# A change to a kernel

A Trainium2 kernel in Tile. Each change is traced through the code before it is run; then its result is given, and at the end why.

## The kernel

This version passes the check below.

~~~python
from contextlib import ExitStack
import concourse.bass as bass
import concourse.tile as tile
from concourse import mybir
from concourse._compat import with_exitstack
from concourse.masks import make_identity
F32 = mybir.dt.float32
U8 = mybir.dt.uint8
AF = mybir.ActivationFunctionType
ALU = mybir.AluOpType
AX = mybir.AxisListType
PSUM = bass.MemoryType.PSUM
HEADS = 16
HD = 8
NQ = 4
HQ = HEADS // NQ
G = 4
AHEAD = 3
LEAD = 2
TOPK = 2
LN_EPS = 1e-5
GATE_EPS = 1e-8
@with_exitstack
def tile_gated_xattn_moe(
    ctx: ExitStack,
    tc: tile.TileContext,
    x: bass.AP,
    context: bass.AP,
    mask: bass.AP,
    g_xattn: bass.AP,
    g_ffn: bass.AP,
    Wq: bass.AP,
    Wk: bass.AP,
    Wv: bass.AP,
    Wo: bass.AP,
    Wg: bass.AP,
    W11: bass.AP,
    W12: bass.AP,
    W2: bass.AP,
    out: bass.AP,
):
    nc = tc.nc
    B, S, D = x.shape
    M, CD = context.shape[1:]
    E, _, I = W11.shape
    P = 128
    NG = B // G
    NC = I // P
    T = G * S
    scale = HD**-0.5
    const = ctx.enter_context(tc.tile_pool(name="const", bufs=1))
    wts = ctx.enter_context(tc.tile_pool(name="wts", bufs=1))
    keep = ctx.enter_context(tc.tile_pool(name="keep", bufs=1))
    xs = [keep.tile([P, G, D], F32, tag=f"x{g}", name=f"x{g}") for g in range(NG)]
    cpool = ctx.enter_context(tc.tile_pool(name="cpool", bufs=AHEAD + 1))
    cs = {}
    def load_x(g):
        nc.sync.dma_start(out=xs[g], in_=x[G * g : G * g + G].rearrange("b t d -> t b d"))
    def load_c(g):
        if g >= NG:
            return
        cs[g] = cpool.tile([M, G, CD], F32, tag="c", name=f"c{g}")
        nc.sync.dma_start(
            out=cs[g], in_=context[G * g : G * g + G].rearrange("b j d -> j b d")
        )
    mask_u8 = const.tile([B, M], U8, name="mask_u8")
    mbc_u8 = const.tile([P, B, M], U8, name="mbc_u8")
    gates = const.tile([P, 2], F32, name="gates")
    wq = wts.tile([D, D], F32, name="wq")
    wk = wts.tile([CD, D], F32, name="wk")
    wv = wts.tile([CD, D], F32, name="wv")
    wo_in = wts.tile([D, D], F32, name="wo_in")
    wg = wts.tile([D, E], F32, name="wg")
    w11 = wts.tile([D, E, I], F32, name="w11")
    w12 = wts.tile([D, E, I], F32, name="w12")
    w2 = wts.tile([P, E, NC, D], F32, name="w2")
    load_x(0)
    load_c(0)
    nc.scalar.dma_start(out=mask_u8, in_=mask)
    nc.scalar.dma_start(out=mbc_u8, in_=mask.partition_broadcast(P))
    nc.scalar.dma_start(out=wq, in_=Wq)
    nc.scalar.dma_start(out=wk, in_=Wk)
    nc.scalar.dma_start(out=wv, in_=Wv)
    nc.scalar.dma_start(out=wo_in, in_=Wo)
    nc.scalar.dma_start(out=wg, in_=Wg)
    nc.scalar.dma_start(out=gates[:, 0:1], in_=g_xattn.partition_broadcast(P))
    nc.scalar.dma_start(out=gates[:, 1:2], in_=g_ffn.partition_broadcast(P))
    for g in range(1, NG):
        load_x(g)
        if g < AHEAD:
            load_c(g)
    nc.sync.dma_start(out=w11, in_=W11.rearrange("e h i -> h e i"))
    nc.sync.dma_start(out=w12, in_=W12.rearrange("e h i -> h e i"))
    nc.sync.dma_start(out=w2, in_=W2.rearrange("e (c p) h -> p e c h", p=P))
    ident = const.tile([P, P], F32, name="ident")
    make_identity(nc, ident)
    neg_half = const.tile([P, G], F32, name="neg_half")
    nc.gpsimd.memset(neg_half, -0.5)
    blk = const.tile([P, NQ, HQ], F32, name="blk")
    nc.gpsimd.memset(blk, 1.0)
    nc.gpsimd.affine_select(
        blk, blk, pattern=[[-32, NQ], [-HD, HQ]], compare_op=ALU.is_ge, fill=0.0,
        base=0, channel_multiplier=1,
    )
    nc.gpsimd.affine_select(
        blk, blk, pattern=[[32, NQ], [HD, HQ]], compare_op=ALU.is_ge, fill=0.0,
        base=HD - 1, channel_multiplier=-1,
    )
    hm = const.tile([P, HQ], F32, name="hm")
    nc.vector.tensor_reduce(hm, blk.rearrange("p q h -> p h q"), AX.X, ALU.add)
    before = const.tile([M, M], F32, name="before")
    nc.gpsimd.memset(before, 1.0)
    nc.gpsimd.affine_select(
        before, before, pattern=[[1, M]], compare_op=ALU.is_gt, fill=0.0,
        base=0, channel_multiplier=-1,
    )
    lower = const.tile([P, E, E], F32, name="lower")
    nc.gpsimd.memset(lower, 1.0)
    nc.gpsimd.affine_select(
        lower, lower, pattern=[[1, E], [-1, E]], compare_op=ALU.is_gt, fill=0.0,
        base=0, channel_multiplier=0,
    )
    tg = const.tile([P, 2], F32, name="tg")
    nc.scalar.activation(tg, gates, AF.Tanh)
    wo = wts.tile([D, D], F32, name="wo")
    nc.vector.tensor_scalar_mul(wo, wo_in, tg[:, 0:1])
    inv64 = const.tile([B, M], F32, name="inv64")
    nc.vector.tensor_scalar(inv64, mask_u8, -1.0, 1.0, ALU.mult, ALU.add)
    none64 = const.tile([B, 1], F32, name="none64")
    nc.vector.tensor_reduce(none64, inv64, AX.X, ALU.min)
    keep64 = const.tile([B, M], F32, name="keep64")
    nc.vector.tensor_scalar(keep64, mask_u8, none64, None, ALU.max)
    keepT = const.tile([M, B], F32, name="keepT")
    firstT = const.tile([M, B], F32, name="firstT")
    with tc.tile_pool(name="ps_m", bufs=1, space=PSUM) as ps_m:
        pk = ps_m.tile([M, B], F32, name="pk")
        nc.tensor.transpose(pk, keep64, ident[:B, :B])
        nc.vector.tensor_copy(keepT, pk)
        pb = ps_m.tile([M, B], F32, name="pb")
        nc.tensor.matmul(pb, before, keepT, start=True, stop=True)
        nc.vector.scalar_tensor_tensor(
            firstT, pb, 0.0, keepT, op0=ALU.is_equal, op1=ALU.mult
        )
    xT2 = keep.tile([P, NG, T], F32, name="xT2")
    wt = keep.tile([P, NG, G, E], F32, name="wt")
    with ExitStack() as ph:
        s2 = ph.enter_context(tc.tile_pool(name="s2", bufs=2))
        s3 = ph.enter_context(tc.tile_pool(name="s3", bufs=4))
        ps_sc = ph.enter_context(tc.tile_pool(name="ps_sc", bufs=2, space=PSUM))
        ps_t = ph.enter_context(tc.tile_pool(name="ps_t", bufs=2, space=PSUM))
        ps_x = ph.enter_context(tc.tile_pool(name="ps_x", bufs=2, space=PSUM))
        def normalised(src, n):
            st = s2.tile([P, G, 6], F32, tag="st", name=f"st_{n}")
            mv = s2.tile([P, G, 2], F32, tag="mv", name=f"mv_{n}")
            for b in range(G):
                nc.vector.bn_stats(st[:, b, :], src[:, b, :])
                nc.vector.bn_aggr(mv[:, b, :], st[:, b, :])
            ve = s2.tile([P, G], F32, tag="ve", name=f"ve_{n}")
            nc.gpsimd.tensor_scalar_add(ve, mv[:, :, 1], LN_EPS)
            rs = s2.tile([P, G], F32, tag="rs", name=f"rs_{n}")
            nc.gpsimd.tensor_tensor(rs, ve, neg_half, ALU.pow)
            xn = s2.tile([P, G, D], F32, tag="xn", name=f"xn_{n}")
            for b in range(G):
                nc.vector.tensor_scalar(
                    xn[:, b, :], src[:, b, :], mv[:, b, 0:1], rs[:, b : b + 1],
                    ALU.subtract, ALU.mult,
                )
            return xn
        def transposed(src, n):
            pt = ps_x.tile([P, T], F32, tag="px", name=f"pt_{n}")
            for b in range(G):
                nc.tensor.transpose(pt[:, b * S : (b + 1) * S], src[:, b, :], ident)
            return pt
        class Group:
            pass
        def prologue(gr, g):
            b0 = G * g
            load_c(g + AHEAD)
            xn = normalised(xs[g], f"a{g}")
            inv = s2.tile([P, G, M], F32, tag="inv", name=f"inv_{g}")
            nc.gpsimd.tensor_scalar(
                inv, mbc_u8[:, b0 : b0 + G, :], -1.0, 1.0, ALU.mult, ALU.add
            )
            none = s2.tile([P, G], F32, tag="none", name=f"none_{g}")
            nc.vector.tensor_reduce(none, inv, AX.X, ALU.min)
            gr.esc = s2.tile([P, G], F32, tag="esc", name=f"esc_{g}")
            nc.gpsimd.tensor_scalar(gr.esc, none, -scale, scale, ALU.mult, ALU.add)
            sel = s2.tile([M, G, M], F32, tag="sel", name=f"sel_{g}")
            dia = s2.tile([M, G, M], F32, tag="dia", name=f"dia_{g}")
            col = [M, G, M]
            nc.gpsimd.tensor_tensor(
                sel, inv[:M], none[:M].unsqueeze(2).to_broadcast(col), ALU.subtract
            )
            nc.gpsimd.tensor_tensor(
                sel, sel, firstT[:, b0 : b0 + G].unsqueeze(2).to_broadcast(col), ALU.mult
            )
            nc.gpsimd.tensor_tensor(
                dia,
                ident[:M, :M].unsqueeze(1).to_broadcast(col),
                keepT[:, b0 : b0 + G].unsqueeze(2).to_broadcast(col),
                ALU.mult,
            )
            nc.gpsimd.tensor_tensor(sel, sel, dia, ALU.add)
            yield
            pc = ps_x.tile([CD, G, M], F32, tag="px", name=f"pc_{g}")
            for b in range(G):
                nc.tensor.matmul(
                    pc[:, b, :], cs[g][:, b, :], sel[:, b, :], start=True, stop=True
                )
            cT = s2.tile([CD, G, M], F32, tag="cT", name=f"cT_{g}")
            nc.scalar.copy(cT, pc)
            pt = transposed(xn, f"a{g}")
            xT = s2.tile([P, T], F32, tag="xT", name=f"xT_{g}")
            nc.vector.tensor_copy(xT, pt)
            yield
            pk = ps_x.tile([P, G, M], F32, tag="px", name=f"pk_{g}")
            nc.tensor.matmul(pk, wk, cT, start=True, stop=True)
            kT = s2.tile([P, G, M], F32, tag="kT", name=f"kT_{g}")
            nc.scalar.copy(kT, pk)
            gr.kb = s2.tile([P, G, HQ, M], F32, tag="kb", name=f"kb_{g}")
            for b in range(G):
                nc.gpsimd.tensor_tensor(
                    gr.kb[:, b],
                    kT[:, b, :].unsqueeze(1).to_broadcast([P, HQ, M]),
                    hm.unsqueeze(2).to_broadcast([P, HQ, M]),
                    ALU.mult,
                )
            pq = ps_x.tile([P, T], F32, tag="px", name=f"pq_{g}")
            nc.tensor.matmul(pq, wq, xT, start=True, stop=True)
            gr.qT = s2.tile([P, T], F32, tag="qT", name=f"qT_{g}")
            nc.scalar.copy(gr.qT, pq)
            yield
            pv = ps_x.tile([M, G, D], F32, tag="px", name=f"pv_{g}")
            gr.va = s2.tile([M, G, HEADS, 32], F32, tag="va", name=f"va_{g}")
            for b in range(G):
                nc.tensor.matmul(pv[:, b, :], cT[:, b, :], wv, start=True, stop=True)
            for b in range(G):
                kc = keepT[:, b0 + b : b0 + b + 1]
                nc.vector.tensor_scalar_mul(
                    gr.va[:, b, :, 0:HD],
                    pv[:, b, :].rearrange("j (h d) -> j h d", d=HD),
                    kc,
                )
                nc.gpsimd.tensor_copy(
                    gr.va[:, b, :, HD:32],
                    kc.unsqueeze(1).to_broadcast([M, HEADS, 32 - HD]),
                )
            gr.ao = s2.tile([P, G, D], F32, tag="ao", name=f"ao_{g}")
        def weights(gr, g, b, f):
            n = f"{g}_{b}_{f}"
            sc = ps_sc.tile([P, 2, 512], F32, tag="sc", name=f"sc_{n}")
            for qq in range(2):
                r = slice(32 * (2 * f + qq), 32 * (2 * f + qq) + 32)
                nc.tensor.matmul(
                    sc[:, qq, : HQ * M],
                    gr.qT[r, b * S : (b + 1) * S],
                    gr.kb[r, b],
                    start=True,
                    stop=True,
                )
            sv = sc[:, :, : HQ * M].rearrange("p q (h j) -> p q h j", j=M)
            mx = s3.tile([P, 2, HQ], F32, tag="mx", name=f"mx_{n}")
            nc.vector.tensor_reduce(mx, sv, AX.X, ALU.max)
            pe = s3.tile([P, 2 * HQ, M], F32, tag="pe", name=f"pe_{n}")
            nc.vector.tensor_tensor(
                pe.rearrange("p (q h) j -> p q h j", q=2),
                sv,
                mx.unsqueeze(3).to_broadcast([P, 2, HQ, M]),
                ALU.subtract,
            )
            nc.scalar.activation(pe, pe, AF.Exp, scale=gr.esc[:, b : b + 1])
            return pe
        def turn(pe, pT, f, n):
            for qq in range(2):
                tp = ps_t.tile([M, HQ, S], F32, tag="tp", name=f"tp_{n}_{f}_{qq}")
                for h in range(HQ):
                    nc.tensor.transpose(tp[:, h, :], pe[:, HQ * qq + h, :], ident)
                h0 = HQ * (2 * f + qq)
                nc.scalar.copy(pT[:, h0 : h0 + HQ, :], tp)
        def mix(gr, b, pT, n):
            po = ps_x.tile([P, HQ, S], F32, tag="px", name=f"po_{n}")
            for h in range(HQ):
                for q in range(NQ):
                    nc.tensor.matmul(
                        po[32 * q : 32 * q + 32, h, :],
                        gr.va[:, b, HQ * q + h, :],
                        pT[:, HQ * q + h, :],
                        start=True,
                        stop=True,
                    )
            oT = s2.tile([P, HQ, S], F32, tag="oT", name=f"oT_{n}")
            nc.scalar.copy(oT, po)
            return oT
        def divide(gr, b, oT, n):
            pb = ps_x.tile([P, HQ, NQ, 32], F32, tag="px", name=f"pb_{n}")
            for h in range(HQ):
                nc.tensor.transpose(pb[:, h], oT[:, h, :], ident)
            rz = s2.tile([P, HQ, NQ, 1], F32, tag="rz", name=f"rz_{n}")
            nc.vector.reciprocal(rz, pb[:, :, :, HD : HD + 1])
            nc.vector.tensor_tensor(
                gr.ao[:, b, :].rearrange("p (q h d) -> p h q d", q=NQ, d=HD),
                pb[:, :, :, 0:HD],
                rz.to_broadcast([P, HQ, NQ, HD]),
                ALU.mult,
            )
        def epilogue(gr, g):
            pa = transposed(gr.ao, f"o{g}")
            aT = s2.tile([P, T], F32, tag="aT", name=f"aT_{g}")
            nc.scalar.copy(aT, pa)
            yield
            py = ps_x.tile([P, G, D], F32, tag="px", name=f"py_{g}")
            for b in range(G):
                nc.tensor.matmul(
                    py[:, b, :], aT[:, b * S : (b + 1) * S], wo, start=True, stop=True
                )
            nc.vector.tensor_tensor(xs[g], xs[g], py, ALU.add)
            xn = normalised(xs[g], f"f{g}")
            yield
            pt = transposed(xn, f"f{g}")
            nc.vector.tensor_copy(xT2[:, g, :], pt)
            yield
            pg = ps_x.tile([P, G, E], F32, tag="px", name=f"pg_{g}")
            for b in range(G):
                nc.tensor.matmul(
                    pg[:, b, :], xT2[:, g, b * S : (b + 1) * S], wg, start=True, stop=True
                )
            ge = [P, G, E]
            gm = s2.tile([P, G, 1], F32, tag="gm", name=f"gm_{g}")
            nc.vector.tensor_reduce(gm, pg, AX.X, ALU.max)
            gp = s2.tile(ge, F32, tag="gp", name=f"gp_{g}")
            nc.vector.tensor_tensor(gp, pg, gm.to_broadcast(ge), ALU.subtract)
            nc.scalar.activation(gp, gp, AF.Exp)
            gs = s2.tile([P, G, 1], F32, tag="gs", name=f"gs_{g}")
            nc.vector.tensor_reduce(gs, gp, AX.X, ALU.add)
            nc.vector.reciprocal(gs, gs)
            nc.vector.tensor_tensor(gp, gp, gs.to_broadcast(ge), ALU.mult)
            gee = [P, G, E, E]
            mine = gp.unsqueeze(3).to_broadcast(gee)
            others = gp.unsqueeze(2).to_broadcast(gee)
            ahead = s2.tile(gee, F32, tag="ahead", name=f"ahead_{g}")
            ties = s2.tile(gee, F32, tag="ties", name=f"ties_{g}")
            nc.vector.tensor_tensor(ahead, others, mine, ALU.is_gt)
            nc.vector.tensor_tensor(ties, others, mine, ALU.is_equal)
            nc.gpsimd.tensor_tensor(
                ties, ties, lower.unsqueeze(1).to_broadcast(gee), ALU.mult
            )
            nc.gpsimd.tensor_tensor(ahead, ahead, ties, ALU.add)
            rank = s2.tile(ge, F32, tag="rank", name=f"rank_{g}")
            nc.vector.tensor_reduce(rank, ahead, AX.X, ALU.add)
            nc.vector.scalar_tensor_tensor(
                gp, rank, float(TOPK), gp, op0=ALU.is_lt, op1=ALU.mult
            )
            gt = s2.tile([P, G, 1], F32, tag="gt", name=f"gt_{g}")
            nc.vector.tensor_reduce(gt, gp, AX.X, ALU.add)
            nc.vector.tensor_scalar_add(gt, gt, GATE_EPS)
            nc.vector.reciprocal(gt, gt)
            nc.vector.tensor_scalar_mul(gt, gt, tg[:, 1:2])
            nc.vector.tensor_tensor(wt[:, g], gp, gt.to_broadcast(ge), ALU.mult)
        units = [(g, b, f) for g in range(NG) for b in range(G) for f in range(2)]
        groups = [Group() for _ in range(NG)]
        for _ in prologue(groups[0], 0):
            pass
        steps = [prologue(groups[1], 1)] if NG > 1 else []
        pes, pTs, oTs = {}, {}, {}
        for i in range(len(units) + LEAD + 2):
            if i < len(units):
                g, b, f = units[i]
                pes[i] = weights(groups[g], g, b, f)
            if 0 <= i - LEAD - 2 and units[i - LEAD - 2][2] == 1:
                g, b, f = units[i - LEAD - 2]
                divide(groups[g], b, oTs.pop((g, b)), f"{g}_{b}")
                if b == G - 1:
                    steps.append(epilogue(groups[g], g))
                    if g + 2 < NG:
                        steps.append(prologue(groups[g + 2], g + 2))
            if 0 <= i - LEAD - 1 < len(units) and units[i - LEAD - 1][2] == 1:
                g, b, f = units[i - LEAD - 1]
                oTs[g, b] = mix(groups[g], b, pTs.pop((g, b)), f"{g}_{b}")
            if 0 <= i - LEAD < len(units):
                g, b, f = units[i - LEAD]
                if f == 0:
                    pTs[g, b] = s2.tile([M, HEADS, S], F32, tag="pT", name=f"pT_{g}_{b}")
                turn(pes.pop(i - LEAD), pTs[g, b], f, f"{g}_{b}")
            steps = [s for s in steps if next(s, s) is not s]
        for s in steps:
            for _ in s:
                pass
    with ExitStack() as ph:
        hp = ph.enter_context(tc.tile_pool(name="hp", bufs=3))
        ps_g = ph.enter_context(tc.tile_pool(name="ps_g", bufs=2, space=PSUM))
        ps_v = ph.enter_context(tc.tile_pool(name="ps_v", bufs=2, space=PSUM))
        ps_o = ph.enter_context(tc.tile_pool(name="ps_o", bufs=3, space=PSUM))
        def up(g, e):
            hT = hp.tile([P, NC, T], F32, tag="hT", name=f"hT_{g}_{e}")
            for c in range(NC):
                cc = slice(c * P, (c + 1) * P)
                pg = ps_g.tile([P, T], F32, tag="pg", name=f"pg_{g}_{e}_{c}")
                nc.tensor.matmul(pg, w11[:, e, cc], xT2[:, g, :], start=True, stop=True)
                pv = ps_v.tile([P, T], F32, tag="pv", name=f"pv_{g}_{e}_{c}")
                nc.tensor.matmul(pv, w12[:, e, cc], xT2[:, g, :], start=True, stop=True)
                sg = hp.tile([P, T], F32, tag="sg", name=f"sg_{g}_{e}_{c}")
                nc.scalar.activation(sg, pg, AF.Silu)
                nc.vector.tensor_tensor(hT[:, c, :], sg, pv, ALU.mult)
            return hT
        def down(g, e, hT):
            po = ps_o.tile([P, G, D], F32, tag="po", name=f"po_{g}_{e}")
            for b in range(G):
                for c in range(NC):
                    nc.tensor.matmul(
                        po[:, b, :], hT[:, c, b * S : (b + 1) * S], w2[:, e, c, :],
                        start=(c == 0), stop=(c == NC - 1),
                    )
            for b in range(G):
                nc.vector.scalar_tensor_tensor(
                    xs[g][:, b, :], po[:, b, :], wt[:, g, b, e : e + 1], xs[g][:, b, :],
                    op0=ALU.mult, op1=ALU.add,
                )
            if e == E - 1:
                nc.sync.dma_start(
                    out=out[G * g : G * g + G].rearrange("b t d -> t b d"), in_=xs[g]
                )
        pending = None
        for g in range(NG):
            for e in range(E):
                hT = up(g, e)
                if pending is not None:
                    down(*pending)
                pending = (g, e, hT)
        down(*pending)
_INS = [
    "x", "ctx_768", "mask_BxS2_bf1", "g_xattn", "g_ffn",
    "L0_xattn_Wq", "L0_xattn_Wk", "L0_xattn_Wv", "L0_xattn_Wo",
    "L0_ffn_Wg", "L0_ffn_W11", "L0_ffn_W12", "L0_ffn_W2",
]
def kernel(**inputs):
    import numpy as _np
    import concourse.bacc as _bacc
    import concourse.tile as _tile
    from concourse import mybir as _mybir
    from concourse.bass_utils import run_bass_kernel_spmd as _run
    nc = _bacc.Bacc("TRN2", target_bir_lowering=False, num_devices=1)
    arrays, args = {}, []
    for name in _INS:
        a = _np.ascontiguousarray(inputs[name])
        arrays[f"in_{name}_dram"] = a
        args.append(
            nc.dram_tensor(
                f"in_{name}_dram", a.shape, _mybir.dt.from_np(a.dtype), kind="ExternalInput"
            ).ap()
        )
    shape = _np.shape(inputs["x"])
    args.append(nc.dram_tensor("out_0_dram", shape, F32, kind="ExternalOutput").ap())
    with _tile.TileContext(nc) as tc:
        tile_gated_xattn_moe(tc, *args)
    r = _run(nc, [arrays], core_ids=[0])
    return r.results[0]["out_0_dram"]
~~~

## The check

Each version is built for the chip and then run in the instruction-level simulator with its race detector on. The run must end, and the outputs must be finite and agree with the reference within bounds. A version can fail by a data race, a semaphore race, a deadlock, NaN or inf, wrong values, a read of memory that it has not written, or a refusal by the build. The simulator fills memory that was never written with NaN and refuses most reads of bytes that still belong to an earlier tile. Tile gives a tile its slot at its first write; tiles of one tag take their slots in the order in which the code first writes them, while other ready work may be reordered; a deadlock over slots is found when the kernel is built.

## Change 1, to the kernel above

~~~diff
--- before.py
+++ after.py
@@ -6,6 +6,7 @@
 from concourse.masks import make_identity
 F32 = mybir.dt.float32
 U8 = mybir.dt.uint8
+I32 = mybir.dt.int32
 AF = mybir.ActivationFunctionType
 ALU = mybir.AluOpType
 AX = mybir.AxisListType
@@ -18,6 +19,8 @@
 AHEAD = 3
 LEAD = 2
 TOPK = 2
+RW = 132
+PAST = 1 << 20
 LN_EPS = 1e-5
 GATE_EPS = 1e-8
 @with_exitstack
@@ -45,9 +48,15 @@
     E, _, I = W11.shape
     P = 128
     NG = B // G
+    NT_ALL = B * S // P
     NC = I // P
     T = G * S
     scale = HD**-0.5
+    NTOK = B * S
+    CAP = NTOK + P
+    NT = (TOPK * NTOK + E * (P - 1)) // P
+    xg = tc.dram_tile([E * CAP, RW], F32, name="xg")
+    yb = tc.dram_tile([TOPK * NTOK, D], F32, name="yb")
     const = ctx.enter_context(tc.tile_pool(name="const", bufs=1))
     wts = ctx.enter_context(tc.tile_pool(name="wts", bufs=1))
     keep = ctx.enter_context(tc.tile_pool(name="keep", bufs=1))
@@ -71,9 +80,6 @@
     wv = wts.tile([CD, D], F32, name="wv")
     wo_in = wts.tile([D, D], F32, name="wo_in")
     wg = wts.tile([D, E], F32, name="wg")
-    w11 = wts.tile([D, E, I], F32, name="w11")
-    w12 = wts.tile([D, E, I], F32, name="w12")
-    w2 = wts.tile([P, E, NC, D], F32, name="w2")
     load_x(0)
     load_c(0)
     nc.scalar.dma_start(out=mask_u8, in_=mask)
@@ -89,9 +95,6 @@
         load_x(g)
         if g < AHEAD:
             load_c(g)
-    nc.sync.dma_start(out=w11, in_=W11.rearrange("e h i -> h e i"))
-    nc.sync.dma_start(out=w12, in_=W12.rearrange("e h i -> h e i"))
-    nc.sync.dma_start(out=w2, in_=W2.rearrange("e (c p) h -> p e c h", p=P))
     ident = const.tile([P, P], F32, name="ident")
     make_identity(nc, ident)
     neg_half = const.tile([P, G], F32, name="neg_half")
@@ -120,6 +123,20 @@
         lower, lower, pattern=[[1, E], [-1, E]], compare_op=ALU.is_gt, fill=0.0,
         base=0, channel_multiplier=0,
     )
+    earlier = const.tile([P, P], F32, name="earlier")
+    nc.gpsimd.memset(earlier, 1.0)
+    nc.gpsimd.affine_select(
+        earlier, earlier, pattern=[[1, P]], compare_op=ALU.is_gt, fill=0.0,
+        base=0, channel_multiplier=-1,
+    )
+    ones = const.tile([P, P], F32, name="ones")
+    nc.gpsimd.memset(ones, 1.0)
+    region = const.tile([P, E], F32, name="region")
+    nc.gpsimd.iota(region, [[CAP, E]], base=0, channel_multiplier=0,
+                   allow_small_or_imprecise_dtypes=True)
+    empty = const.tile([P, RW], F32, name="empty")
+    nc.gpsimd.memset(empty[:, :D], 0.0)
+    nc.gpsimd.iota(empty[:, D:].bitcast(I32), [[0, RW - D]], base=PAST, channel_multiplier=0)
     tg = const.tile([P, 2], F32, name="tg")
     nc.scalar.activation(tg, gates, AF.Tanh)
     wo = wts.tile([D, D], F32, name="wo")
@@ -141,15 +158,16 @@
         nc.vector.scalar_tensor_tensor(
             firstT, pb, 0.0, keepT, op0=ALU.is_equal, op1=ALU.mult
         )
-    xT2 = keep.tile([P, NG, T], F32, name="xT2")
-    wt = keep.tile([P, NG, G, E], F32, name="wt")
+    wt = keep.tile([P, NG, G, TOPK], F32, name="wt")
+    run = keep.tile([P, NT_ALL + 1, E], F32, name="run")
+    nc.gpsimd.memset(run[:, 0], 0.0)
     with ExitStack() as ph:
         s2 = ph.enter_context(tc.tile_pool(name="s2", bufs=2))
         s3 = ph.enter_context(tc.tile_pool(name="s3", bufs=4))
         ps_sc = ph.enter_context(tc.tile_pool(name="ps_sc", bufs=2, space=PSUM))
         ps_t = ph.enter_context(tc.tile_pool(name="ps_t", bufs=2, space=PSUM))
         ps_x = ph.enter_context(tc.tile_pool(name="ps_x", bufs=2, space=PSUM))
-        def normalised(src, n):
+        def normalised(src, n, dst=None):
             st = s2.tile([P, G, 6], F32, tag="st", name=f"st_{n}")
             mv = s2.tile([P, G, 2], F32, tag="mv", name=f"mv_{n}")
             for b in range(G):
@@ -159,7 +177,9 @@
             nc.gpsimd.tensor_scalar_add(ve, mv[:, :, 1], LN_EPS)
             rs = s2.tile([P, G], F32, tag="rs", name=f"rs_{n}")
             nc.gpsimd.tensor_tensor(rs, ve, neg_half, ALU.pow)
-            xn = s2.tile([P, G, D], F32, tag="xn", name=f"xn_{n}")
+            xn = dst
+            if dst is None:
+                xn = s2.tile([P, G, D], F32, tag="xn", name=f"xn_{n}")
             for b in range(G):
                 nc.vector.tensor_scalar(
                     xn[:, b, :], src[:, b, :], mv[:, b, 0:1], rs[:, b : b + 1],
@@ -171,6 +191,10 @@
             for b in range(G):
                 nc.tensor.transpose(pt[:, b * S : (b + 1) * S], src[:, b, :], ident)
             return pt
+        def apart(i, group):
+            i = getattr(i, "ins", i)
+            tc.declare_no_dep(i, group=group, reason="rows of their own")
+            tc.add_to_no_dep_group(group, i)
         class Group:
             pass
         def prologue(gr, g):
@@ -314,15 +338,24 @@
                     py[:, b, :], aT[:, b * S : (b + 1) * S], wo, start=True, stop=True
                 )
             nc.vector.tensor_tensor(xs[g], xs[g], py, ALU.add)
-            xn = normalised(xs[g], f"f{g}")
+            rows = s2.tile([P, G, TOPK, RW], F32, tag="rows", name=f"rows_{g}")
+            xn = rows[:, :, 0, :D]
+            normalised(xs[g], f"f{g}", xn)
+            nc.gpsimd.tensor_copy(rows[:, :, 1, :D], xn)
+            for k in range(TOPK):
+                nc.gpsimd.iota(
+                    rows[:, :, k, D:].bitcast(I32), [[S, G], [0, RW - D]],
+                    base=k * NTOK + g * T, channel_multiplier=1,
+                )
             yield
             pt = transposed(xn, f"f{g}")
-            nc.vector.tensor_copy(xT2[:, g, :], pt)
+            xT2 = s2.tile([P, T], F32, tag="xT2", name=f"xT2_{g}")
+            nc.vector.tensor_copy(xT2, pt)
             yield
             pg = ps_x.tile([P, G, E], F32, tag="px", name=f"pg_{g}")
             for b in range(G):
                 nc.tensor.matmul(
-                    pg[:, b, :], xT2[:, g, b * S : (b + 1) * S], wg, start=True, stop=True
+                    pg[:, b, :], xT2[:, b * S : (b + 1) * S], wg, start=True, stop=True
                 )
             ge = [P, G, E]
             gm = s2.tile([P, G, 1], F32, tag="gm", name=f"gm_{g}")
@@ -347,15 +380,54 @@
             nc.gpsimd.tensor_tensor(ahead, ahead, ties, ALU.add)
             rank = s2.tile(ge, F32, tag="rank", name=f"rank_{g}")
             nc.vector.tensor_reduce(rank, ahead, AX.X, ALU.add)
-            nc.vector.scalar_tensor_tensor(
-                gp, rank, float(TOPK), gp, op0=ALU.is_lt, op1=ALU.mult
-            )
-            gt = s2.tile([P, G, 1], F32, tag="gt", name=f"gt_{g}")
-            nc.vector.tensor_reduce(gt, gp, AX.X, ALU.add)
-            nc.vector.tensor_scalar_add(gt, gt, GATE_EPS)
+            took = s2.tile([P, TOPK, G, E], F32, tag="took", name=f"took_{g}")
+            both = s2.tile(ge, F32, tag="both", name=f"both_{g}")
+            for k in range(TOPK):
+                nc.gpsimd.tensor_scalar(took[:, k], rank, float(k), None, ALU.is_equal)
+            nc.gpsimd.tensor_tensor(both, took[:, 0], took[:, 1], ALU.add)
+            for b in range(G):
+                i = g * G + b
+                nc.gpsimd.tensor_tensor(run[:, i + 1], run[:, i], both[:, b], ALU.add)
+            gk = s2.tile([P, TOPK, G, E], F32, tag="gk", name=f"gk_{g}")
+            nc.gpsimd.tensor_tensor(
+                gk, took, gp.unsqueeze(1).to_broadcast([P, TOPK, G, E]), ALU.mult
+            )
+            wk_ = s2.tile([P, TOPK, G], F32, tag="wk_", name=f"wk_{g}")
+            nc.vector.tensor_reduce(wk_, gk, AX.X, ALU.add)
+            gt = s2.tile([P, G], F32, tag="gt", name=f"gt_{g}")
+            nc.gpsimd.tensor_tensor(gt, wk_[:, 0], wk_[:, 1], ALU.add)
+            nc.gpsimd.tensor_scalar_add(gt, gt, GATE_EPS)
             nc.vector.reciprocal(gt, gt)
-            nc.vector.tensor_scalar_mul(gt, gt, tg[:, 1:2])
-            nc.vector.tensor_tensor(wt[:, g], gp, gt.to_broadcast(ge), ALU.mult)
+            nc.gpsimd.tensor_scalar_mul(gt, gt, tg[:, 1:2])
+            nc.gpsimd.tensor_tensor(
+                wt[:, g].rearrange("p b k -> p k b"), wk_,
+                gt.unsqueeze(1).to_broadcast([P, TOPK, G]), ALU.mult,
+            )
+            yield
+            pp = ps_x.tile(ge, F32, tag="px", name=f"pp_{g}")
+            nc.tensor.matmul(pp, earlier, both, start=True, stop=False)
+            nc.tensor.matmul(pp, ones, run[:, g * G : (g + 1) * G], start=False, stop=True)
+            place = s2.tile(ge, F32, tag="place", name=f"place_{g}")
+            nc.vector.tensor_tensor(
+                place, pp, region.unsqueeze(1).to_broadcast(ge), ALU.add
+            )
+            at = s2.tile([P, TOPK, G, E], F32, tag="at", name=f"at_{g}")
+            nc.gpsimd.tensor_tensor(
+                at, took, place.unsqueeze(1).to_broadcast([P, TOPK, G, E]), ALU.mult
+            )
+            to = s2.tile([P, TOPK, G], F32, tag="to", name=f"to_{g}")
+            nc.vector.tensor_reduce(to, at, AX.X, ALU.add)
+            dest = s2.tile([P, TOPK, G], I32, tag="dest", name=f"dest_{g}")
+            nc.gpsimd.tensor_copy(dest, to)
+            for b in range(G):
+                for k in range(TOPK):
+                    i = nc.gpsimd.indirect_dma_start(
+                        out=xg[:, :],
+                        out_offset=bass.IndirectOffsetOnAxis(ap=dest[:, k, b : b + 1], axis=0),
+                        in_=rows[:, b, k, :],
+                        in_offset=None,
+                    )
+                    apart(i, "dispatch")
         units = [(g, b, f) for g in range(NG) for b in range(G) for f in range(2)]
         groups = [Group() for _ in range(NG)]
         for _ in prologue(groups[0], 0):
@@ -385,48 +457,145 @@
         for s in steps:
             for _ in s:
                 pass
+    tab = const.tile([P, 2, NT], I32, name="tab")
+    ends = const.tile([P, E], I32, name="ends")
     with ExitStack() as ph:
-        hp = ph.enter_context(tc.tile_pool(name="hp", bufs=3))
-        ps_g = ph.enter_context(tc.tile_pool(name="ps_g", bufs=2, space=PSUM))
-        ps_v = ph.enter_context(tc.tile_pool(name="ps_v", bufs=2, space=PSUM))
-        ps_o = ph.enter_context(tc.tile_pool(name="ps_o", bufs=3, space=PSUM))
-        def up(g, e):
-            hT = hp.tile([P, NC, T], F32, tag="hT", name=f"hT_{g}_{e}")
-            for c in range(NC):
-                cc = slice(c * P, (c + 1) * P)
-                pg = ps_g.tile([P, T], F32, tag="pg", name=f"pg_{g}_{e}_{c}")
-                nc.tensor.matmul(pg, w11[:, e, cc], xT2[:, g, :], start=True, stop=True)
-                pv = ps_v.tile([P, T], F32, tag="pv", name=f"pv_{g}_{e}_{c}")
-                nc.tensor.matmul(pv, w12[:, e, cc], xT2[:, g, :], start=True, stop=True)
-                sg = hp.tile([P, T], F32, tag="sg", name=f"sg_{g}_{e}_{c}")
-                nc.scalar.activation(sg, pg, AF.Silu)
-                nc.vector.tensor_tensor(hT[:, c, :], sg, pv, ALU.mult)
-            return hT
-        def down(g, e, hT):
-            po = ps_o.tile([P, G, D], F32, tag="po", name=f"po_{g}_{e}")
-            for b in range(G):
+        s1 = ph.enter_context(tc.tile_pool(name="s1", bufs=1))
+        ps_c = ph.enter_context(tc.tile_pool(name="ps_c", bufs=1, space=PSUM))
+        pc = ps_c.tile([P, E], F32, name="pcount")
+        nc.tensor.matmul(pc, ones, run[:, NT_ALL], start=True, stop=True)
+        endf = s1.tile([P, E], F32, name="endf")
+        nc.vector.tensor_tensor(endf, pc, region, ALU.add)
+        nc.vector.tensor_copy(ends, endf)
+        ti = s1.tile([P, E], I32, name="ti")
+        nc.vector.tensor_scalar(ti, pc, float(P - 1), None, ALU.add)
+        nc.vector.tensor_single_scalar(ti, ti, P.bit_length() - 1, ALU.logical_shift_right)
+        nt = s1.tile([P, E], F32, name="nt")
+        nc.vector.tensor_copy(nt, ti)
+        ee = [P, E, E]
+        t8 = s1.tile(ee, F32, name="t8")
+        nc.vector.tensor_tensor(t8, lower, nt.unsqueeze(1).to_broadcast(ee), ALU.mult)
+        first = s1.tile([P, E], F32, name="first")
+        nc.vector.tensor_reduce(first, t8, AX.X, ALU.add)
+        after = s1.tile([P, E], F32, name="after")
+        nc.vector.tensor_tensor(after, first, nt, ALU.add)
+        tn = s1.tile([P, NT], F32, name="tn")
+        nc.gpsimd.iota(tn, [[1, NT]], base=0, channel_multiplier=0,
+                       allow_small_or_imprecise_dtypes=True)
+        last = s1.tile([P, 1], F32, name="last")
+        nc.vector.tensor_scalar(last, after[:, E - 1 : E], -1.0, None, ALU.add)
+        nc.vector.tensor_scalar(tn, tn, last, None, ALU.min)
+        te = [P, NT, E]
+        ge_ = s1.tile(te, F32, name="ge_")
+        af = after.unsqueeze(1).to_broadcast(te)
+        nc.vector.tensor_tensor(ge_, tn.unsqueeze(2).to_broadcast(te), af, ALU.is_ge)
+        ex = s1.tile([P, NT], F32, name="ex")
+        nc.vector.tensor_reduce(ex, ge_, AX.X, ALU.add)
+        nc.vector.tensor_tensor(ge_, ge_, af, ALU.mult)
+        st_ = s1.tile([P, NT], F32, name="st_")
+        nc.vector.tensor_reduce(st_, ge_, AX.X, ALU.max)
+        nc.vector.tensor_tensor(tn, tn, st_, ALU.subtract)
+        nc.vector.tensor_scalar(tn, tn, float(P), None, ALU.mult)
+        row = s1.tile([P, NT], F32, name="row")
+        nc.vector.scalar_tensor_tensor(row, ex, float(CAP), tn, op0=ALU.mult, op1=ALU.add)
+        nc.vector.tensor_copy(tab[:, 0], row)
+        nc.vector.tensor_copy(tab[:, 1], ex)
+    for e in range(E):
+        r = nc.sync.value_load(
+            ends[0:1, e : e + 1], min_val=e * CAP, max_val=e * CAP + NTOK
+        )
+        apart(nc.sync.dma_start(out=xg[bass.ds(r, P), :], in_=empty), "dispatch")
+    with ExitStack() as ph:
+        lp = ph.enter_context(tc.tile_pool(name="lp", bufs=6))
+        hp = ph.enter_context(tc.tile_pool(name="hp", bufs=4))
+        ps_a = ph.enter_context(tc.tile_pool(name="ps_a", bufs=2, space=PSUM))
+        ps_g = ph.enter_context(tc.tile_pool(name="ps_g", bufs=4, space=PSUM))
+        ps_o = ph.enter_context(tc.tile_pool(name="ps_o", bufs=2, space=PSUM))
+        class Tile:
+            pass
+        def load(t):
+            ti = Tile()
+            r = nc.sync.value_load(
+                tab[0:1, 0, t : t + 1], min_val=0, max_val=(E - 1) * CAP + NTOK
+            )
+            e = nc.sync.value_load(tab[0:1, 1, t : t + 1], min_val=0, max_val=E - 1)
+            ti.x = lp.tile([P, RW], F32, tag="x", name=f"xt_{t}")
+            nc.sync.dma_start(out=ti.x, in_=xg[bass.ds(r, P), :])
+            ti.w1 = lp.tile([D, 2, I], F32, tag="w1", name=f"w1_{t}")
+            for j, w in enumerate((W11, W12)):
+                nc.sync.dma_start(
+                    out=ti.w1[:, j, :],
+                    in_=w[bass.ds(e, 1)].rearrange("e h i -> (e h) i"),
+                )
+            ti.w2 = lp.tile([P, NC, D], F32, tag="w2", name=f"w2_{t}")
+            nc.sync.dma_start(
+                out=ti.w2, in_=W2[bass.ds(e, 1)].rearrange("e (c p) h -> p (e c) h", p=P)
+            )
+            return ti
+        def turned(ti, t):
+            pt = ps_a.tile([P, P], F32, tag="pt", name=f"ptt_{t}")
+            nc.tensor.transpose(pt, ti.x[:, :D], ident)
+            ti.xT = hp.tile([P, P], F32, tag="xT", name=f"xTt_{t}")
+            nc.vector.tensor_copy(ti.xT, pt)
+        def up(ti, t):
+            pu = ps_g.tile([P, 2, NC, P], F32, tag="pu", name=f"pu_{t}")
+            for j in range(2):
                 for c in range(NC):
                     nc.tensor.matmul(
-                        po[:, b, :], hT[:, c, b * S : (b + 1) * S], w2[:, e, c, :],
-                        start=(c == 0), stop=(c == NC - 1),
+                        pu[:, j, c], ti.w1[:, j, c * P : (c + 1) * P], ti.xT,
+                        start=True, stop=True,
                     )
-            for b in range(G):
-                nc.vector.scalar_tensor_tensor(
-                    xs[g][:, b, :], po[:, b, :], wt[:, g, b, e : e + 1], xs[g][:, b, :],
-                    op0=ALU.mult, op1=ALU.add,
-                )
-            if e == E - 1:
+            sg = hp.tile([P, NC, P], F32, tag="sg", name=f"sgt_{t}")
+            nc.scalar.activation(sg, pu[:, 0], AF.Silu)
+            ti.hT = hp.tile([P, NC, P], F32, tag="hT", name=f"hTt_{t}")
+            nc.vector.tensor_tensor(ti.hT, sg, pu[:, 1], ALU.mult)
+        def down(ti, t):
+            po = ps_o.tile([P, D], F32, tag="po", name=f"pot_{t}")
+            for c in range(NC):
+                nc.tensor.matmul(
+                    po, ti.hT[:, c], ti.w2[:, c], start=(c == 0), stop=(c == NC - 1)
+                )
+            y = hp.tile([P, D], F32, tag="y", name=f"y_{t}")
+            nc.scalar.copy(y, po)
+            i = nc.gpsimd.indirect_dma_start(
+                out=yb[:, :],
+                out_offset=bass.IndirectOffsetOnAxis(
+                    ap=ti.x[:, D : D + 1].bitcast(I32), axis=0
+                ),
+                in_=y,
+                in_offset=None,
+                bounds_check=TOPK * NTOK - 1,
+                oob_is_err=False,
+            )
+            apart(i, "results")
+        ts = {}
+        for t in range(NT + 3):
+            if t < NT:
+                ts[t] = load(t)
+                turned(ts[t], t)
+            if 0 <= t - 1 < NT:
+                up(ts[t - 1], t - 1)
+            if 0 <= t - 3 < NT:
+                down(ts.pop(t - 3), t - 3)
+    with ExitStack() as ph:
+        yp = ph.enter_context(tc.tile_pool(name="yp", bufs=6))
+        for g in range(NG):
+            ys = yp.tile([P, TOPK, G, D], F32, tag="ys", name=f"ys_{g}")
+            for k in range(TOPK):
+                r = k * NTOK + g * T
                 nc.sync.dma_start(
-                    out=out[G * g : G * g + G].rearrange("b t d -> t b d"), in_=xs[g]
-                )
-        pending = None
-        for g in range(NG):
-            for e in range(E):
-                hT = up(g, e)
-                if pending is not None:
-                    down(*pending)
-                pending = (g, e, hT)
-        down(*pending)
+                    out=ys[:, k],
+                    in_=yb[r : r + T].rearrange("(b t) d -> t b d", t=S),
+                )
+            for k in range(TOPK):
+                for b in range(G):
+                    nc.vector.scalar_tensor_tensor(
+                        xs[g][:, b, :], ys[:, k, b], wt[:, g, b, k : k + 1], xs[g][:, b, :],
+                        op0=ALU.mult, op1=ALU.add,
+                    )
+            nc.scalar.dma_start(
+                out=out[G * g : G * g + G].rearrange("b t d -> t b d"), in_=xs[g]
+            )
 _INS = [
     "x", "ctx_768", "mask_BxS2_bf1", "g_xattn", "g_ffn",
     "L0_xattn_Wq", "L0_xattn_Wk", "L0_xattn_Wv", "L0_xattn_Wo",
~~~

### Trace

1. Hunks in the diff's order.
   - Constants: `I32`, `RW = 132`, `PAST = 1 << 20`, `NT_ALL`, `NTOK`, `CAP`, `NT`. DRAM tiles `xg` and `yb` are new.
   - The resident `w11`, `w12`, `w2` tiles and their three loads go.
   - New constants: `earlier`, `ones`, `region`, `empty`.
   - `xT2` moves from `keep` to `s2`. `wt` shrinks to TOPK columns. `run` is new.
   - `normalised` gets a destination, and `apart` wraps the no-dependency groups.
   - The epilogue builds `rows` and `took`/`both`/`run`, then `place`, `dest` and eight scatters per group.
   - A table phase writes `tab` and `ends` from one PSUM tile.
   - Eight filler DMAs go into `xg`.
   - The expert phase works per 128-row tile, with pools `lp`, `hp`, `ps_a`, `ps_g`, `ps_o`.
   - A combine phase reads `yb`.

2. Sizes. The input shapes are not printed. The names `keep64` and `t8` suggest B=64 and E=8, and the `ident` uses imply S=D=128. With these, NTOK=8192, CAP=8320, NT=(16384+1016)//128=135 and NG=16. `pu` is `[P, 2, NC, P]`, which for NC=2 is 2048 bytes, exactly one bank. Banks in the expert phase: 2+4+2=8, which is the whole PSUM. In the attention phase `sc` is 4096 bytes, two banks, times 2, plus 2 and 2, again 8. `ps_m` and `ps_c` live in other scopes.

3. SBUF. Removed: `xT2` at 32 KiB and the expert weights. Added: `rows` 4224 bytes times 2, `run` 65·8·4=2080 bytes, `lp` about 3.6 KiB times 6, `ys` 4 KiB times 6. Growth is small and partly phase-scoped, so no sum is needed.

4. Constants. `earlier` keeps 1 where i−p>0, so `matmul(pp, earlier, both)` gives for token i the number of earlier tokens p<i in the same b. `ones` with `run[:, g*G : (g+1)*G]` adds the totals of all earlier batches. The order is `start=True, stop=False`, then `start=False, stop=True` over the same 32 columns. The Trainium skill's PSUM page says a matmul without `first_mm` accumulates where the bit is set; the first matmul sets every one of those columns, so the sum is right.

5. Who writes `run`? `memset(run[:, 0], 0.0)` writes slot 0. Group 0 writes slots 1..4, group 8 writes 33..36, group 15 writes 61..64. Group 8's `pp` reads 32..35: slot 32 comes from group 7 and 33..35 from its own b=0..2. The count matmul reads `run[:, NT_ALL]`=slot 64, written last. Could epilogue g+1 be traced before g has written its slots? Groups are eight units apart and the epilogue has six segments at one per trip, so g comes first. The final drain walks `steps` in list order.

6. Do ranks form a permutation? `lower` adds ties only for a smaller expert index, so ranks 0 and 1 each occur once per token. `took[:, k]` is then one-hot, and `wk_` holds the two gate values. Their sum plus `GATE_EPS`, the reciprocal and `tg[:, 1:2]` match the old formula. `wt` is written through a strided view by GpSimd, all in SBUF.

7. Operands. The GpSimd additions read `rank`, `took`, `place`, `wk_` and `rows`, all SBUF. `pp` and `pcount` are read by VectorE with only one PSUM input each. `sg` times `pu[:, 1]` likewise has one. Matmul operands are in SBUF. `pu` takes four `start=True` matmuls in one bank, but none accumulates, so clearing bits harms nothing.

8. Row identity. The iota gives k·NTOK + g·T + b·S + p in int32 over four columns per row. `rows[:, :, 1, :D]` is copied from `xn`. DMA moves these bits without a cast because every side is F32. TensorE transposes only `ti.x[:, :D]`, so the subnormal-looking ids never pass an ALU. The combine reads `yb[k*NTOK + g*T ...]` as `(b t)` with t=S, the same numbering.

9. Capacity. An expert receives each token at most once, so its count is ≤8192 and the filler reaches count+128 ≤ CAP. Values stay below 66560, exact in fp32. Is a scatter row shared with a filler row? Scatters occupy 0..n−1 and filler n..n+127 of the region, so omitting order inside `"dispatch"` loses nothing.

10. Table. For counts such as 2000 and 2100: `ti`=(2000+127)>>7=16 and 17. `first`=0, 16; `after`=16, 33. t=0: `ex`=0, `st_`=0, row 0. t=16: `ex`=1, `st_`=16, row 8320. t=20: row 8320+512. `row` stays within the `value_load` bounds. Experts with no token give equal `after` values and are skipped. The last tile of an expert reads at most 127 rows past n, all filler; their id 1<<20 exceeds `TOPK * NTOK - 1` and is dropped with `oob_is_err=False`. No unwritten row is read.

11. Surplus trips. Used tiles number the sum of ceil(n/128), normally about 132, while NT=135. `tensor_scalar(tn, tn, last, None, ALU.min)` makes t=132..134 repeat tile 131. Each repeat scatters the same ids into `yb`, and `apart(i, "results")` drops the ordering among them. `y` has four slots, so these neighbours are not ordered by a slot reuse. The Trainium skill's DMA page says two DMAs through one engine are not ordered in their writes. These are therefore overlapping writes with no wait between them. Their contents are the same bytes: same `xg` rows, same weights, same instruction sequence. Either landing order gives the same `yb`. Whether the detector resolves the indirect addresses and reports such a pair is not shown by the printed lines.

12. Readers of the groups. `load` reads `xg[bass.ds(r, P), :]` and the combine reads `yb[...]`; neither read is put in a group, so their dependency on the writers stands by the form of the calls. The body of `declare_no_dep` is left out. A read of `yb` sees all tiles' scatters if each member stays tracked.

13. Slots. Trip t loads t and turns t, then `up(t-1)`, then `down(t-3)`. At t=6 the seventh `x` needs slot 0; its last reader is the scatter of `down(0)`, traced at trip 3. `hT` written at trip t+1 and read at t+3 keeps three live of four. `pu` is drained in the same trip as its matmuls. No cycle. `rows` has two slots and group g+2 waits for the scatters of g, traced long before.

14. Weights. `W11[bass.ds(e, 1)]` becomes `[D, I]` and W2 becomes `[P, NC, D]`, matching `w1[:, j, :]` and `w2`. `e` is at most E−1 because `tn` ≤ total−1 < `after[E-1]`.

15. Weighing. Routing, counts, capacity, filler and combine arithmetic close. The riskiest new access is the repeated scatter of the final tile into `yb`, a possible data race, made benign in value by the clamp through `ALU.min`, which gives the repeats identical bytes. The row separation of `dispatch` closes by `CAP = NTOK + P` and the exact prefix counts. The forecast is a pass, with a reported race as the main alternative.

Verdict before the run: it passes the check (chance of passing: 60 in 100).

### Result

The version failed with a data race.

~~~text
RaceCondition: Single-core race (core 0)
WRITE(yb_58) without proper synchronization with prior op WRITE(yb_58) that updates DMASW3_49 to 528, but this WRITE only waited on DMASW3_49 >= 512. Both are SDMA packets (numbered per (queue, engine) ring, over the whole run, in the order their producers registered them): prior is packet #259 on SWDGE queue 0 (qPoolDynamic) engine 0; current is packet #260 on SWDGE queue 0 (qPoolDynamic) engine 0: same ring (engine 0), but no packet from #259 up to (not including) #260 carries DMB or WB, and a bit on the later packet itself orders nothing before it. Remedy: DMB or WB on the earlier packet (o [cut]
Prior Instruction I-13949 :  PL DMACopy wait:S[Activation_49]>=793 out=[dt.float32@yb_58_set:[[128, 16384], [1, 128]]] in=[dt.float32@y_131_13945_set:[[128, 128], [1, 128]], dt.int32@xt_131_13784_set+128:[[132, 128], [1, 1]], R[Pool_val_16383_13947]] queue=qPoolDynamic mode=Copy oob_is_err=False cce_op=AluOpType.bypass single_packet=False ant_dge_precooked=False  update:S[DMASW3_49]+=16
Current Instruction I-13966 :  PL DMACopy wait:S[Activation_49]>=795 out=[dt.float32@yb_58_set:[[128, 16384], [1, 128]]] in=[dt.float32@y_132_13962_set:[[128, 128], [1, 128]], dt.int32@xt_132_13830_set+128:[[132, 128], [1, 1]], R[Pool_val_16383_13964]] queue=qPoolDynamic mode=Copy oob_is_err=False cce_op=AluOpType.bypass single_packet=False ant_dge_precooked=False  update:S[DMASW4_49]+=16
  Fil
~~~

## Trying a fix

Step 11 found it: prior `y_131` and current `y_132` write the same rows of `yb_58`, and the second awaited only 512 of DMASW3_49's 528. Equal bytes excuse nothing. Surplus trips need ids beyond `bounds_check`, so a filler block of their own replaces the clamp.

~~~diff
--- before.py
+++ after.py
@@ -56,5 +56,5 @@
     CAP = NTOK + P
     NT = (TOPK * NTOK + E * (P - 1)) // P
-    xg = tc.dram_tile([E * CAP, RW], F32, name="xg")
+    xg = tc.dram_tile([E * CAP + P, RW], F32, name="xg")
     yb = tc.dram_tile([TOPK * NTOK, D], F32, name="yb")
     const = ctx.enter_context(tc.tile_pool(name="const", bufs=1))
@@ -483,7 +483,5 @@
         nc.gpsimd.iota(tn, [[1, NT]], base=0, channel_multiplier=0,
                        allow_small_or_imprecise_dtypes=True)
-        last = s1.tile([P, 1], F32, name="last")
-        nc.vector.tensor_scalar(last, after[:, E - 1 : E], -1.0, None, ALU.add)
-        nc.vector.tensor_scalar(tn, tn, last, None, ALU.min)
+        nc.vector.tensor_scalar(tn, tn, after[:, E - 1 : E], None, ALU.min)
         te = [P, NT, E]
         ge_ = s1.tile(te, F32, name="ge_")
@@ -500,5 +498,5 @@
         nc.vector.scalar_tensor_tensor(row, ex, float(CAP), tn, op0=ALU.mult, op1=ALU.add)
         nc.vector.tensor_copy(tab[:, 0], row)
-        nc.vector.tensor_copy(tab[:, 1], ex)
+        nc.vector.tensor_scalar(tab[:, 1], ex, float(E - 1), None, ALU.min)
     for e in range(E):
         r = nc.sync.value_load(
@@ -506,4 +504,5 @@
         )
         apart(nc.sync.dma_start(out=xg[bass.ds(r, P), :], in_=empty), "dispatch")
+    apart(nc.sync.dma_start(out=xg[E * CAP : E * CAP + P, :], in_=empty), "dispatch")
     with ExitStack() as ph:
         lp = ph.enter_context(tc.tile_pool(name="lp", bufs=6))
@@ -517,5 +516,5 @@
             ti = Tile()
             r = nc.sync.value_load(
-                tab[0:1, 0, t : t + 1], min_val=0, max_val=(E - 1) * CAP + NTOK
+                tab[0:1, 0, t : t + 1], min_val=0, max_val=E * CAP
             )
             e = nc.sync.value_load(tab[0:1, 1, t : t + 1], min_val=0, max_val=E - 1)
~~~

A surplus trip now gets `ex` = E and `st_` equal to the total, hence row E·CAP, where the added block holds only `PAST` ids; its scatter writes nothing. The expert index is held at E−1, and zero rows give finite zeros. Real tiles keep their rows. The new risk is a scatter with every row dropped, or a tracked dependency of the added block; both resemble accesses that the run already made, so a pass is likely. Chance of passing: 80 in 100.

The patched version passed the check.

The pass confirms that surplus trips with dropped rows leave no pair for the detector; the patched version was not run on a chip. The patch cures the repeated write: the "results" promise now holds, without added order. "replaces the clamp" is inexact: `tn` is still clamped, now at `after[:, E - 1 : E]`. It costs 128 more rows in `xg` and one filler DMA; surplus trips still load and compute.

## Why change 1 failed

The rule is in the Trainium skill's DMA page: sharing a queue or engine orders no two writes; a completion wait does. Before the change results were added into `xs[g]` in SBUF, where Tile ordered them, and each group stored its own rows of `out` once.

On a chip (not run), both scatters carry the same bytes from the same rows and weights, and the combine's reads are outside the group. By the code only the checker objects.

The trace in hindsight. Step 11 found the pair, then treated equal bytes as a defence and left open whether the checker would report it. Contents play no part in the message's wording. `tensor_scalar(tn, tn, last, None, ALU.min)` beside `apart(i, "results")`, with reason "rows of their own", showed that the promise was false for repeated tiles, and step 11 also established that the four `y` slots give no wait between them. Step 15 called this the riskiest new access but let the identical bytes outweigh it; it should have forecast the race. That needed only fewer than 135 used tiles, and step 11 itself estimated about 132.

Step 5 miscounts: the epilogue has four `yield` lines, hence five segments. The ordering conclusion still holds.

To carry over. When a change declares DMA writes free of dependencies because their rows are distinct, test the padded or clamped loop trips as well. A repeated tile whose writes land, with no wait between them and the first tile's writes, is a race for the detector even if the bytes are identical.
